# A change to a kernel

A Trainium2 kernel in Tile. Each change is traced through the code before it is run; then its result is given, and at the end why.

## The inputs

From the reference program:

~~~python
kernel_name = 'mk_flamingo_gated_d4_seqx_r8_c6f1cf'
~~~

The reference program's inputs, by name, type and shape:

~~~text
x: float32 [4, 256, 128]
ctx_1024: float32 [4, 256, 128]
mask_BxSxS2_bk0: bool [4, 256, 256]
g_xattn: float32 [4]
g_ffn: float32 [4]
L0_xattn_Wq: float32 [128, 128]
L0_xattn_Wk: float32 [128, 128]
L0_xattn_Wv: float32 [128, 128]
L0_xattn_Wo: float32 [128, 128]
L0_ffn_W_Q: float32 [128, 128]
L0_ffn_W_K: float32 [128, 128]
L0_ffn_W_O: float32 [128, 128]
L0_ffn_W_inv: float32 [128, 128]
L0_ffn_V_fwd: float32 [8, 128, 64]
L0_ffn_W_fwd: float32 [8, 128, 64]
L0_ffn_U_fwd: float32 [8, 128, 64]
L0_ffn_b_fwd: float32 [8, 128]
L0_ffn_V_inv: float32 [8, 128, 64]
L0_ffn_W_inv_exp: float32 [8, 128, 64]
L0_ffn_U_inv: float32 [8, 128, 64]
L0_ffn_b_inv: float32 [8, 128]
L0_ffn_router_w1: float32 [128, 128]
L0_ffn_router_b1: float32 [128]
L0_ffn_router_w2: float32 [8, 128]
L0_ffn_router_b2: float32 [8]
L0_ffn_alpha_bi: float32 []
L0_ffn_expert_bias: float32 [8]
L1_xattn_Wq: float32 [1024, 128]
L1_xattn_Wkv: float32 [2048, 128]
L1_xattn_Wo: float32 [128, 1024]
L1_xattn_nbias: float32 [1]
L1_ffn_centroids: float32 [8, 128]
L1_ffn_gamma: float32 [8, 128]
L1_ffn_beta: float32 [8, 128]
L1_ffn_W1: float32 [8, 512, 128]
L1_ffn_b1: float32 [8, 512]
L1_ffn_W2: float32 [8, 128, 512]
L1_ffn_b2: float32 [8, 128]
L2_ffn_kernel: float32 [128, 128]
L2_ffn_bias: float32 [128]
L2_ffn_a: float32 [128, 16]
L2_ffn_b: float32 [16, 128]
L3_xattn_ln_l_w: float32 [128]
L3_xattn_ln_l_b: float32 [128]
L3_xattn_ln_c_w: float32 [128]
L3_xattn_ln_c_b: float32 [128]
L3_xattn_Wq: float32 [128, 1024]
L3_xattn_Wkv: float32 [128, 2048]
L3_xattn_Wo: float32 [1024, 128]
L3_xattn_bo: float32 [128]
L3_ffn_gate_w: float32 [8, 128]
L3_ffn_gate_k: float32 [8, 128, 512]
L3_ffn_up_k: float32 [8, 128, 512]
L3_ffn_down_k: float32 [8, 512, 128]
L3_ffn_sh_gate: float32 [128, 256]
L3_ffn_sh_up: float32 [128, 256]
L3_ffn_sh_down: float32 [256, 128]
~~~

## The kernel

This version passes the check below. Parts that the changes do not touch are left out, as marked.

~~~python
import math
from contextlib import ExitStack
import numpy as np
import concourse.bass as bass
import concourse.tile as tile
from concourse import bass_isa, mybir
from concourse._compat import with_exitstack
from concourse.masks import make_identity
F32 = mybir.dt.float32
U8 = mybir.dt.uint8
I32 = mybir.dt.int32
AF = mybir.ActivationFunctionType
ALU = mybir.AluOpType
AX = mybir.AxisListType
P = 128
B, S, D = 4, 256, 128
T = S // P
G = 2
GT = G * T
GN = G * S
H = 16
E = 8
EPS = 1e-5
SCALE8 = 1.0 / math.sqrt(8.0)
FEATS, PAIRS, VALUES = 20, 7, 5
BLOCK = P
LATER = 40.0
ROUND = 12582912.0
@with_exitstack
def flamingo_kernel(ctx: ExitStack, tc: tile.TileContext, a: dict, out: bass.AP):
    nc = tc.nc
    const = ctx.enter_context(tc.tile_pool(name="const", bufs=1))
    wts = ctx.enter_context(tc.tile_pool(name="wts", bufs=1))
    work = ctx.enter_context(tc.tile_pool(name="work", bufs=2))
    small = ctx.enter_context(tc.tile_pool(name="small", bufs=4))
    dram = ctx.enter_context(tc.tile_pool(name="dram", bufs=2, space=bass.MemoryType.DRAM))
    psum = ctx.enter_context(tc.tile_pool(name="psum", bufs=2, space=bass.MemoryType.PSUM))
    def ps_mm(shape, name):
        return psum.tile(shape, F32, tag="mm", name=name, bufs=6)
    def ps_sum(shape, g, name):
        return psum.tile(shape, F32, tag=f"sum{g}", name=name, bufs=1)
    def ps_pair(name):
        return [ps_mm([P, 512], f"{name}_{i}") for i in range(2)]
    def feat(name):
        return work.tile([P, GN], F32, tag="feat", name=name, bufs=FEATS)
    def feat2(name):
        return feat(name).rearrange("p (c q) -> p c q", c=2)
    def pair(shape, name):
        return work.tile(shape, F32, tag="pr", name=name, bufs=PAIRS)
    def tokens(name):
        return work.tile([P, S], F32, tag="s1k", name=name, bufs=4)
# ... lines 52 to 63 left out
    def load(name, shape, src, tag=None):
# ... lines 65 to 73 left out
    def load_wide(i, src, down=False):
# ... lines 75 to 83 left out
    early = wts.tile([P, 7, D], F32, tag="small", name="early", bufs=1)
# ... lines 85 to 91 left out
    f0 = {n: load_early(2 + i, n) for i, n in enumerate(("L0f_WQT", "L0f_WKT", "L0f_WinvT", "L0f_WOT", "L0f_w1T"))}
# ... lines 93 to 105 left out
    ctx_tm = load("ctx_tm", [P, B, T, D], a["ctx"].rearrange("b (t p) d -> p b t d", p=P))
# ... lines 107 to 112 left out
    centT = load("centT", [P, E], a["L1f_centT"])
# ... lines 114 to 119 left out
    lnlw = load("lnlw", [P, 1], a["L3x_ln_l_w"])
    lnlb = load("lnlb", [P, 1], a["L3x_ln_l_b"])
    lncw = load("lncw", [P, 1], a["L3x_ln_c_w"])
    lncb = load("lncb", [P, 1], a["L3x_ln_c_b"])
    bo3 = load("bo3", [1, D], a["L3x_bo"])
    gwT = load("gwT", [P, E], a["L3f_gate_wT"])
    ident = const.tile([P, P], F32, name="ident")
# ... lines 127 to 157 left out
    nc.gpsimd.memset(neghalf, -0.5)
# ... lines 159 to 165 stand in the diff
    row8 = tokens("row8")[:, 0:P].rearrange("p (j e) -> p j e", j=4)
# ... lines 167 to 172 left out
        t = work.tile([P, T, H, 32], F32, tag="va", name=f"va_{name}", bufs=VALUES)
# ... lines 174 to 176 left out
    tg = const.tile([P, 8], F32, name="tg")
# ... lines 178 to 185 left out
    nc.vector.tensor_reduce(wmax, wk2, AX.X, ALU.max, apply_absolute_value=True)
# ... lines 187 to 192 left out
    wq2 = const.tile([P, D], F32, name="wq2")
# ... lines 194 to 223 stand in the diff
        o = feat(name)
        evac(o, pp)
        return o
    def attention8(batches, start, finish, layer):
        rows = [slice(32 * j, 32 * j + 32) for j in range(4)]
# ... lines 229 to 239 stand in the diff
                    for j, r in enumerate(rows):
                        nc.tensor.matmul(
                            self.sc[j][:, qt, :],
                            lhsT=self.qp[c // 2][r, c % 2, qt * P : (qt + 1) * P],
                            rhs=self.kp[c // 2][r, c % 2, :],
                            start=True,
                            stop=True,
# ... lines 247 to 258 stand in the diff
                nc.vector.tensor_tensor(self.qm[c // 2][:, c % 2, :], pm, self.qp[c // 2][:, c % 2, :], ALU.add)
            def weights(self, c):
                st = [ps_mm([P, T, S], f"st_{self.name}_{c}_{j}") for j in range(4)]
# ... lines 262 to 271 left out
                for n in range(2):
                    pw = pair([P, 2, T, S], f"pw_{self.name}_{c}_{n}")
                    for i in range(2):
                        nc.scalar.activation(pw[:, i], st[2 * n + i], AF.Exp, scale=SCALE8)
# ... lines 276 to 296 stand in the diff
                    pf = ps_mm([P, H, 32], f"pfo_{self.name}_{t}")
# ... lines 298 to 303 left out
                    nc.vector.reciprocal(rs[:, t, :], pf[:, :, 8])
# ... lines 305 to 346 stand in the diff
            for ci in range(2):
                c = 2 * cp + ci
# ... lines 349 to 352 left out
        def project(self, cp):
            self.qh[cp] = self.wide(self.wq, self.qT, cp, "qh")
            self.kh[cp] = self.wide(self.wkv, self.srcT, cp, "kh")
        def project_values(self, n):
            va = self.va[n] = work.tile([P, T, 8, 64], F32, tag="va", name=f"va_{self.name}_{n}", bufs=VALUES)
# ... lines 358 to 367 left out
        def scores(self, c):
# ... lines 369 to 378 left out
                    )
# ... lines 380 to 397 stand in the diff
                        ps[32 * k : 32 * k + 32, :],
                        lhsT=tri[:, P : P + 32],
                        rhs=pr[k // 2][:, k % 2, kt * S : (kt + 1) * S],
# ... lines 401 to 408 stand in the diff
            else:
                nc.vector.tensor_scalar(rs, ps, self.eps, None, ALU.add)
                nc.vector.reciprocal(rs, rs)
        def divide(self, cp):
            pb = ps_mm([P, 2, S], f"pb_{self.name}_{cp}")
            for ci in range(2):
                nc.tensor.matmul(pb[:, ci, :], lhsT=sel64[:, ci, :], rhs=self.rs[cp], start=True, stop=True)
            nc.vector.tensor_tensor(self.oT[cp], self.oT[cp], pb, ALU.mult)
        def output(self):
            pf = ps_mm([P, T, D], f"pf_{self.name}")
            for t in range(T):
                if self.bias is not None:
                    nc.tensor.matmul(pf[:, t, :], lhsT=ones, rhs=self.bias, start=True, stop=False)
                for c in range(8):
                    nc.tensor.matmul(
# ... lines 424 to 426 left out
                        start=(c == 0 and self.bias is None),
                        stop=(c == 7),
# ... lines 429 to 472 stand in the diff
        nc.vector.tensor_tensor(o, o, idx8, ALU.mult)
        first = small.tile([P, GT], F32, tag="first", name=f"first_{name}")
# ... lines 475 to 477 left out
    def softmax8(lg, n, name):
        m = small.tile([P, n], F32, tag="smm", name=f"smm_{name}")
# ... lines 480 to 485 stand in the diff
        nc.vector.tensor_tensor(lg, lg, s.unsqueeze(2).to_broadcast([P, n, E]), ALU.mult)
# ... lines 487 to 489 left out
    for layer, k in ((1, 1), (3, 2)):
        for g in range(B // G):
            t = dram.tile([blocks(k) * BLOCK, D], F32, tag=f"rows{layer}", name=f"rows_f{layer}_{g}")
            zeroed = nc.sync.dma_start(
                out=t.rearrange("(j p) d -> p j d", p=P), in_=zero.unsqueeze(1).to_broadcast([P, blocks(k), D])
# ... lines 495 to 502 stand in the diff
            self.xs = {}
            hot = hots[0]
            if len(hots) == 2:
                hot = small.tile([P, GT, E], F32, tag="hot12", name=f"hot_{name}", bufs=2)
# ... lines 507 to 509 left out
            for i in range(2):
                nc.tensor.matmul(
                    pc[:, i].rearrange("p t e -> p (t e)"),
                    lhsT=tri[:, i * P : (i + 1) * P],
                    rhs=hf,
# ... lines 515 to 520 stand in the diff
                nc.vector.tensor_tensor(cum[:, t + 1, :], pc[:, 1, t, :], cum[:, t, :], ALU.add)
            blk = small.tile([P, E], F32, tag="blk", name=f"blk_{name}", bufs=2)
# ... lines 523 to 528 stand in the diff
            nc.vector.tensor_reduce(first, bb, AX.X, ALU.add)
            nc.vector.scalar_tensor_tensor(blk, blk, float(BLOCK), first, ALU.mult, ALU.add)
# ... lines 531 to 534 left out
            for i, h in enumerate(hots):
                at = small.tile([P, GT, E], F32, tag="at", name=f"at_{name}_{i}", bufs=2)
                nc.vector.tensor_tensor(at, base, h, ALU.mult)
                sf = small.tile([P, GT], F32, tag="sf", name=f"sf_{name}_{i}", bufs=2)
                nc.vector.tensor_reduce(sf, at, AX.X, ALU.add)
                si = small.tile([P, GT], I32, tag="si", name=f"si_{name}_{i}", bufs=4)
# ... lines 541 to 546 stand in the diff
            )
            es = small.tile([1, 16], F32, tag="es", name=f"es_{name}", bufs=2)
# ... lines 549 to 554 stand in the diff
                    slots_of[self.name][0],
                    bass.IndirectOffsetOnAxis(ap=self.slots[i][:, t : t + 1], axis=0),
# ... lines 557 to 571 left out
        def fetch(self, j):
            k = min(self.n, j + 4)
            t = self.xs[j // 4] = feat(f"xs_{self.name}_{j}").rearrange("p (j d) -> p j d", j=4)
            read = nc.sync.dma_start(out=t[:, 0 : k - j, :], in_=self.rv[:, j:k, :])
            for w in self.writes:
                self.need(read, w)
        def expert(self, j, engines):
            return nc.values_load(
                self.experts[0:1, j : j + 1],
                engines=engines,
                min_val=0,
                max_val=E - 1,
                skip_runtime_bounds_check_because="a count of ones that was held to E - 1",
            )
        def run(self, width, weights, down_weights, turn, up, cost):
            name, n = self.name, self.n
# ... lines 588 to 610 stand in the diff
                        py, lhsT=h[:, f, :], rhs=wd[:, f * P : (f + 1) * P], start=(f == 0), stop=(f == 3)
                    )
                if j % 4 == 0:
                    ys[0] = feat(f"ys_{name}_{j}").rearrange("p (j d) -> p j d", j=4)
# ... lines 615 to 634 stand in the diff
                for t in range(GT):
# ... lines 636 to 640 left out
    def start0(b):
        cb = ctxT[:, b * S : (b + 1) * S]
        qp, kp = [feat2(f"qp0_{b}_{n}") for n in range(2)], [feat2(f"kp0_{b}_{n}") for n in range(2)]
        va = values8(f"a0_{b}")
        xT = tokens(f"xT0_{b}")
        def keys(n):
            pt = ps_mm([P, 2, S], f"pk0_{b}_{n}")
            for ci in range(2):
                nc.tensor.matmul(pt[:, ci, :], lhsT=wk0[:, 2 * n + ci, :], rhs=cb, start=True, stop=True)
            nc.scalar.activation(kp[n], pt, AF.Identity, bias=ones8)
        def queries(n):
            pt = ps_mm([P, 2, S], f"pq0_{b}_{n}")
            for ci in range(2):
                nc.tensor.matmul(pt[:, ci, :], lhsT=wq0[:, 2 * n + ci, :], rhs=xT, start=True, stop=True)
            nc.scalar.copy(qp[n], pt)
        def values():
            pv = ps_mm([P, T, H, 8], f"pv0_{b}")
            for t in range(T):
                nc.tensor.matmul(
                    pv[:, t].rearrange("p h e -> p (h e)"),
                    lhsT=cb[:, t * P : (t + 1) * P],
                    rhs=wv0,
                    start=True,
# ... lines 664 to 709 stand in the diff
            plg.rearrange("p r t e -> p (r t) e"),
# ... lines 711 to 719 stand in the diff
            for t in range(GT):
# ... lines 721 to 724 left out
            evac(w_, pw)
            wT.append(w_)
# ... lines 727 to 733 stand in the diff
                nc.sync.dma_start(
# ... lines 735 to 737 left out
        def products(n, wb):
# ... lines 739 to 742 left out
            pr = feat(f"f0pr_{g}_{n}")
# ... lines 744 to 748 left out
        po = ps_sum([P, GN], g, f"f0po_{g}")
# ... lines 750 to 753 left out
        behind = []
        for n in range(8):
            if n + 2 < 8:
                wbs.append(spread(n + 2))
            behind.append((n, products(n, wbs.pop(0))))
# ... lines 759 to 775 stand in the diff
            pr = pair([P, 2, 512], f"pr_{name}")
            for jj in range(2):
                nc.vector.scalar_tensor_tensor(pr[:, jj, :], sc[jj], 0.125, neg, ALU.mult, ALU.add)
# ... lines 779 to 809 stand in the diff
        for t in range(GT):
# ... lines 811 to 822 stand in the diff
            nc.vector.tensor_scalar(xT, pt, st[:, 516:517], st[:, 517:518], ALU.mult, ALU.add)
        def up(st, xT, name):
# ... lines 825 to 828 left out
            for f in range(4):
                bf = st[:, 512 + f : 513 + f]
                if f < 2:
                    nc.scalar.activation(h[:, f, :], pp[:, f, :], AF.Relu, bias=bf)
                else:
# ... lines 834 to 845 stand in the diff
        xpad = pair([P, T, 4, 4, 32], f"xpad_{b}")
        def keys(n):
            nc.gpsimd.dma_start(out=kp[n], in_=a["L2x_ctxT"][:, b, 2 * n : 2 * n + 2, :])
            nc.scalar.activation(kp[n], kp[n], AF.Identity, bias=ones8)
        def queries(n):
            pt = ps_mm([P, 2, S], f"pq2_{b}_{n}")
            for ci in range(2):
                for t in range(T):
                    nc.tensor.transpose(
                        pt[:, ci, t * P : (t + 1) * P], xpad[:, t, 2 * n + ci].rearrange("p j e -> p (j e)"), ident
                    )
# ... lines 857 to 882 stand in the diff
            nc.vector.tensor_scalar(pr[:, jj, :], sc[jj], 88.0, -88.0, ALU.min, ALU.max)
        nc.scalar.activation(pr, pr, AF.Exp, scale=0.125)
        return pr
    def affine_transposed(src, w, bias, name, tag):
        pt = ps_mm([P, S], f"pt_{name}")
        for t in range(T):
# ... lines 889 to 928 stand in the diff
        nc.vector.tensor_tensor(dst, pp[1], sl, ALU.mult)
    def feed3(g):
        r, xT, weight = groups3[g]
        hs = [feat(f"f3hs_{g}_{f}") for f in range(2)]
        for f in range(2):
            fs = slice(f * P, (f + 1) * P)
            pp = ps_pair(f"pp_f3sh_{g}_{f}")
# ... lines 936 to 942 stand in the diff
                nc.tensor.matmul(
                    py[:, t, :], lhsT=hs[f][:, t * P : (t + 1) * P], rhs=shared["shd"][:, f, :], start=(f == 0), stop=(f == 1)
# ... lines 945 to 951 stand in the diff
# ... lines 952 to 976 left out
# ... lines 977 to 986 stand in the diff
            late = wts.tile([P, 7, D], F32, tag="small", name="late", bufs=1)
            shared["shg"] = late[:, 0:2, :].rearrange("p c d -> p (c d)")
            shared["shu"] = late[:, 2:4, :].rearrange("p c d -> p (c d)")
            shared["shd"] = late[:, 4:6, :]
# ... lines 991 to 1020 stand in the diff
# ... lines 1021 to 1109 left out
~~~

## The check

Each version is built for the chip and then run in the instruction-level simulator with its race detector on. The run must end, and the outputs must be finite and agree with the reference within bounds. A version can fail by a data race, a semaphore race, a deadlock, NaN or inf, wrong values, a read of memory that it has not written, or a refusal by the build. The simulator fills memory that was never written with NaN and refuses most reads of bytes that still belong to an earlier tile. Tile gives a tile its slot at its first write; tiles of one tag take their slots in the order in which the code first writes them, while other ready work may be reordered; a deadlock over slots is found when the kernel is built.

## Change 1, to the kernel above

~~~diff
--- before.py
+++ after.py
@@ -159,7 +159,7 @@
     ones = const.tile([1, P], F32, name="ones")
     nc.gpsimd.memset(ones, 1.0)
     nmx = []
-    for i in range(2):
+    for i in range(4):
         t = const.tile([P, T, 4, 32], F32, name=f"nmx{i}")
         nc.gpsimd.memset(t, 0.0)
         nmx.append(t)
@@ -194,30 +194,54 @@
     nc.vector.tensor_scalar(wq2, wk2, rscale, ROUND, ALU.mult, ALU.add)
     nc.vector.tensor_scalar(wq2, wq2, ROUND, 7.0, ALU.subtract, ALU.min)
     nc.vector.tensor_scalar(wq2, wq2, -8.0, wscale, ALU.max, ALU.mult)
+    streams, now = [], [0.0]
+    class Stream:
+        def __init__(self, steps, later=0.0):
+            self.steps, self.at, self.done = steps, now[0] + later, False
+            streams.append(self)
+    def run_streams():
+        while streams:
+            s = min(streams, key=lambda s: s.at)
+            now[0] = s.at
+            cost = next(s.steps, None)
+            if cost is None:
+                s.done = True
+                streams.remove(s)
+            else:
+                s.at += cost
+    def joined(*others):
+        while not all(s.done for s in others):
+            yield 0.5
+    HOP = 0.7
     def layernorm(src, dst, name):
-        st = small.tile([P, T, 6], F32, tag="bnst", name=f"st_{name}")
-        mv = small.tile([P, T, 2], F32, tag="bnmv", name=f"mv_{name}")
-        for t in range(T):
+        n = src.shape[1]
+        st = small.tile([P, n, 6], F32, tag="bnst", name=f"st_{name}")
+        mv = small.tile([P, n, 2], F32, tag="bnmv", name=f"mv_{name}")
+        for t in range(n):
             nc.vector.bn_stats(st[:, t, :], src[:, t, :])
+        for t in range(n):
             nc.vector.bn_aggr(mv[:, t, :], st[:, t, :])
-        ve = small.tile([P, T], F32, tag="bnve", name=f"ve_{name}")
+        ve = small.tile([P, n], F32, tag="bnve", name=f"ve_{name}")
         nc.gpsimd.tensor_scalar(ve, mv[:, :, 1], EPS, None, ALU.add)
-        rs = small.tile([P, T], F32, tag="bnrs", name=f"rs_{name}")
+        rs = small.tile([P, n], F32, tag="bnrs", name=f"rs_{name}")
         nc.gpsimd.tensor_tensor(rs, ve, neghalf, ALU.pow)
-        for t in range(T):
+        yield 2.2
+        for t in range(n):
             o, i = dst(t), src[:, t, :]
             if len(o.shape) > 2:
                 i = i.rearrange("p (c j e) -> p c j e", c=4, j=4)
             nc.vector.tensor_scalar(o, i, mv[:, t, 0:1], rs[:, t : t + 1], ALU.subtract, ALU.mult)
+        yield HOP
     def normed(src, name, tag="ln"):
         o = work.tile([P, T, D], F32, tag=tag, name=name, bufs=4 if tag == "fe" else 2)
-        layernorm(src, lambda t: o[:, t, :], name)
+        yield from layernorm(src, lambda t: o[:, t, :], name)
         return o
     def transposed(dst, src, name):
         pt = ps_mm([P, S], f"pt_{name}")
         for t in range(T):
             nc.tensor.transpose(pt[:, t * P : (t + 1) * P], src[:, t, :], ident)
         evac(dst, pt)
+        yield HOP
     def project(w, src, name):
         pp = ps_mm([P, GN], f"pp_{name}")
         nc.tensor.matmul(pp, lhsT=w, rhs=src, start=True, stop=True)
@@ -229,11 +253,10 @@
         class Batch:
             def __init__(self, b):
                 self.b, self.name = b, f"a{layer}_{b}"
-                self.qp, self.kp, self.va, self.pieces = start(b)
+                self.qp, self.kp, self.va, steps = start(b)
+                self.begun = Stream(steps)
                 self.oT, self.qm = {}, {}
-            def begin(self, n):
-                for _ in range(min(n, len(self.pieces))):
-                    self.pieces.pop(0)()
+                self.nmx = nmx[2 * (b % 2) : 2 * (b % 2) + 2]
             def scores(self, c):
                 self.sc = [ps_mm([P, T, S], f"sc_{self.name}_{c}_{j}") for j in range(4)]
                 for qt in range(T):
@@ -247,12 +270,12 @@
                         )
             def maxima(self, c):
                 for j in range(4):
-                    nc.vector.tensor_reduce(nmx[c % 2][:, :, j, 8], self.sc[j], AX.X, ALU.max, negate=True)
+                    nc.vector.tensor_reduce(self.nmx[c % 2][:, :, j, 8], self.sc[j], AX.X, ALU.max, negate=True)
             def less_max(self, c):
                 pm = ps_mm([P, S], f"pm_{self.name}_{c}")
                 for t in range(T):
                     nc.tensor.transpose(
-                        pm[:, t * P : (t + 1) * P], nmx[c % 2][:, t].rearrange("p j e -> p (j e)"), ident
+                        pm[:, t * P : (t + 1) * P], self.nmx[c % 2][:, t].rearrange("p j e -> p (j e)"), ident
                     )
                 if c % 2 == 0:
                     self.qm[c // 2] = feat2(f"qm_{self.name}_{c}")
@@ -276,21 +299,21 @@
                     out.append(pw)
                 return out
             def values(self, c, pw):
-                if c % 2 == 0:
-                    self.po = ps_sum([P, 2, S], self.b // G, f"po_{self.name}_{c}")
+                po = ps_sum([P, S], self.b // G, f"po_{self.name}_{c}")
                 for kt in range(T):
                     for j, r in enumerate(rows):
                         nc.tensor.matmul(
-                            self.po[r, c % 2, :],
+                            po[r, :],
                             lhsT=self.va[:, kt, 4 * c + j, :],
                             rhs=pw[j // 2][:, j % 2, kt, :],
                             start=(kt == 0),
                             stop=(kt == T - 1),
                         )
-                if c % 2 == 1:
+                if c % 2 == 0:
                     self.oT[c // 2] = feat2(f"oTp_{self.name}_{c}")
-                    nc.scalar.copy(self.oT[c // 2], self.po)
-            def divided(self):
+                nc.scalar.copy(self.oT[c // 2][:, c % 2, :], po)
+            def finished(self):
+                yield HOP
                 o = tokens(f"o_{self.name}").rearrange("p (t h e) -> p t h e", t=T, h=H)
                 rs = small.tile([P, T, H], F32, tag="rs", name=f"rs_{self.name}")
                 for t in range(T):
@@ -305,42 +328,40 @@
                     nc.vector.tensor_tensor(
                         o[:, t], pf[:, :, 0:8], rs[:, t, :].unsqueeze(2).to_broadcast([P, H, 8]), ALU.mult
                     )
-                return o.rearrange("p t h e -> p t (h e)")
-        def after(a, c, pw):
-            a.values(c, pw)
-            if c == 3:
-                finish(a.b, a.divided())
-        a = Batch(batches[0])
-        for _ in range(len(a.pieces)):
-            a.begin(1)
-            yield 0.6
+                yield 1.3
+                yield from finish(self.b, o.rearrange("p t h e -> p t (h e)"))
+        a, following, behind, ends = Batch(batches[0]), None, None, []
+        yield from joined(a.begun)
         a.scores(0)
         a.maxima(0)
-        yield 3.0
-        behind, following = None, None
+        yield 2.0
         for n in range(4 * len(batches)):
             c, last = n % 4, n // 4 + 1 == len(batches)
-            if c == 1 and not last:
+            if c == 0 and not last:
                 following = Batch(batches[n // 4 + 1])
-            if following:
-                following.begin(2)
+            if c == 3 and not last:
+                yield from joined(following.begun)
             ahead = a if c < 3 else following
             a.less_max(c)
             if ahead:
                 ahead.scores((c + 1) % 4)
                 ahead.maxima((c + 1) % 4)
-            yield 1.2
+            yield 1.1
             if behind:
-                after(*behind)
+                behind[0].values(*behind[1:])
+                if behind[1] == 3:
+                    ends.append(Stream(behind[0].finished()))
             behind = (a, c, a.weights(c))
+            yield 1.8
             if c == 3:
                 a, following = following, None
-            yield 1.8
-        yield 1.5
-        after(*behind)
+        yield 1.0
+        behind[0].values(*behind[1:])
+        ends.append(Stream(behind[0].finished()))
+        yield from joined(*ends)
     class Heads64:
-        def __init__(self, b, name):
-            self.b, self.name = b, name
+        def __init__(self, b):
+            self.b = b
             self.prs, self.oT, self.rs, self.qh, self.kh, self.va = {}, {}, {}, {}, {}, {}
         def wide(self, w, src, cp, name):
             pp = ps_mm([P, 2, S], f"pw_{name}_{self.name}_{cp}")
@@ -380,18 +401,21 @@
             self.prs[c] = self.weigh(sc, f"{self.name}_{c}")
         def values(self, cp):
             po = ps_sum([P, 2, S], self.b // G, f"po_{self.name}_{cp}")
-            ps = ps_mm([P, S], f"ps_{self.name}_{cp}")
-            pr = [self.prs.pop(2 * cp + ci) for ci in range(2)]
             for ci in range(2):
                 for kt in range(T):
                     for jj in range(2):
                         nc.tensor.matmul(
                             po[64 * jj : 64 * jj + 64, ci, :],
                             lhsT=self.va[cp // 2][:, kt, 4 * (cp % 2) + 2 * ci + jj, :],
-                            rhs=pr[ci][:, jj, kt * S : (kt + 1) * S],
+                            rhs=self.prs[2 * cp + ci][:, jj, kt * S : (kt + 1) * S],
                             start=(kt == 0),
                             stop=(kt == T - 1),
                         )
+            self.oT[cp] = feat2(f"oT_{self.name}_{cp}")
+            nc.scalar.copy(self.oT[cp], po)
+        def sums(self, cp):
+            ps = ps_mm([P, S], f"ps_{self.name}_{cp}")
+            pr = [self.prs.pop(2 * cp + ci) for ci in range(2)]
             for kt in range(T):
                 for k in range(4):
                     nc.tensor.matmul(
@@ -401,8 +425,6 @@
                         start=(kt == 0),
                         stop=(kt == T - 1),
                     )
-            self.oT[cp] = feat2(f"oT_{self.name}_{cp}")
-            nc.scalar.copy(self.oT[cp], po)
             rs = self.rs[cp] = tokens(f"rs_{self.name}_{cp}")
             if self.eps is None:
                 nc.vector.reciprocal(rs, ps)
@@ -429,44 +451,47 @@
                     )
             nc.vector.scalar_tensor_tensor(x[self.b], pf, self.gate, x[self.b], ALU.mult, ALU.add)
     def attention64(batches, start, done):
-        a = start(batches[0])
-        a.project(0)
-        a.scores(0)
-        a.scores(1)
-        a.project_values(0)
-        yield 5.2
-        a.project_values(1)
-        behind, following = None, None
-        for n in range(4 * len(batches)):
-            cp, last = n % 4, n // 4 + 1 == len(batches)
-            if cp < 3:
-                a.project(cp + 1)
-                a.scores(2 * cp + 2)
-                a.scores(2 * cp + 3)
-            elif not last:
-                following.project(0)
-                following.scores(0)
-                following.scores(1)
-            yield 3.5
-            a.values(cp)
-            yield 2.6
-            if behind:
-                behind[0].divide(behind[1])
-                if behind[1] == 3:
-                    behind[0].output()
-                    yield from done(behind[0].b)
-            behind = (a, cp)
-            if cp == 1 and not last:
-                following = start(batches[n // 4 + 1])
-            if cp >= 2 and not last:
-                following.project_values(cp - 2)
-            if cp == 3:
-                a = following
-            yield 2.6
-        behind[0].divide(3)
-        behind[0].output()
-        yield 3.6
-        yield from done(behind[0].b)
+        hs = [Heads64(b) for b in batches]
+        begun, ends = {}, []
+        steps = [(h, cp) for h in hs for cp in range(4)]
+        def at(n):
+            return steps[n] if 0 <= n < len(steps) else None
+        def ended(h):
+            yield HOP
+            h.output()
+            yield 3.6 + HOP
+            yield from done(h.b)
+        for n in range(-2, len(steps) + 1):
+            if n == -2 or (n % 4 == 0 and n // 4 + 1 < len(hs)):
+                h = hs[0 if n == -2 else n // 4 + 1]
+                begun[h] = Stream(start(h))
+            two, one, this, past = at(n + 2), at(n + 1), at(n), at(n - 1)
+            if two and two[1] == 0:
+                yield from joined(begun[two[0]])
+            if one:
+                one[0].scores(2 * one[1])
+                yield 0.9
+            if two:
+                two[0].project(two[1])
+                yield 1.7
+            if this:
+                this[0].values(this[1])
+                yield 1.3
+            if one:
+                one[0].scores(2 * one[1] + 1)
+                yield 0.9
+            if this:
+                this[0].sums(this[1])
+                yield 0.9
+            if one and one[1] % 2 == 0:
+                one[0].project_values(one[1] // 2)
+                yield 1.7
+            if past:
+                past[0].divide(past[1])
+                yield 0.9
+                if past[1] == 3:
+                    ends.append(Stream(ended(past[0])))
+        yield from joined(*ends)
     def first_is_max(s, m, name):
         o = small.tile([P, GT, E], F32, tag="hot", name=f"hot_{name}")
         nc.vector.tensor_tensor(o, s, m.unsqueeze(2).to_broadcast([P, GT, E]), ALU.is_equal)
@@ -480,6 +505,7 @@
         nc.vector.tensor_reduce(m, lg, AX.X, ALU.max)
         nc.vector.tensor_tensor(lg, lg, m.unsqueeze(2).to_broadcast([P, n, E]), ALU.subtract)
         nc.scalar.activation(lg, lg, AF.Exp)
+        yield 1.0
         s = small.tile([P, n], F32, tag="sms", name=f"sms_{name}")
         nc.vector.tensor_reduce(s, lg, AX.X, ALU.add)
         nc.vector.reciprocal(s, s)
@@ -495,8 +521,10 @@
             )
             slots_of[f"f{layer}_{g}"] = t, zeroed
     class Routed:
-        def __init__(self, hots, src, g, name):
+        def __init__(self, g, name):
             self.name, self.g = name, g
+        def assign(self, hots, src):
+            name = self.name
             n = self.n = blocks(len(hots))
             rows, zeroed = slots_of[name]
             self.rv = rows.rearrange("(j p) d -> p j d", p=P)
@@ -515,6 +543,7 @@
                     start=True,
                     stop=True,
                 )
+            yield HOP
             cum = small.tile([P, GT + 1, E], F32, tag="cum", name=f"cum_{name}", bufs=2)
             nc.vector.memset(cum[:, 0, :], 0.0)
             for t in range(GT):
@@ -523,6 +552,7 @@
             nc.vector.tensor_scalar(blk, cum[:, GT, :], 0.5 * BLOCK - 0.5, 1.0 / BLOCK, ALU.add, ALU.mult)
             nc.vector.tensor_scalar(blk, blk, ROUND, None, ALU.add)
             nc.vector.tensor_scalar(blk, blk, ROUND, None, ALU.subtract)
+            yield 1.5
             bb = small.tile([P, E, E], F32, tag="bb", name=f"bb_{name}", bufs=2)
             nc.vector.tensor_tensor(bb, below, blk.unsqueeze(1).to_broadcast([P, E, E]), ALU.mult)
             first = small.tile([P, E], F32, tag="first8", name=f"first_{name}", bufs=2)
@@ -541,6 +571,7 @@
                 nc.vector.tensor_copy(si, sf)
                 self.slots.append(si)
                 self.moves += [(i, t, src) for t in range(GT)]
+            yield 1.5
             ef = small.tile([1, 16, E], F32, tag="ef", name=f"ef_{name}", bufs=2)
             nc.vector.scalar_tensor_tensor(
                 ef, nth, float(BLOCK), blk[0:1].unsqueeze(1).to_broadcast([1, 16, E]), ALU.mult, ALU.is_ge
@@ -549,6 +580,7 @@
             nc.vector.tensor_reduce(es, ef, AX.X, ALU.add)
             self.experts = small.tile([1, 16], I32, tag="ei", name=f"ei_{name}", bufs=2)
             nc.vector.tensor_scalar(self.experts, es, float(E - 1), None, ALU.min)
+            yield from self.dispatch()
         def dispatch(self):
             for i, t, src in self.moves:
                 write = nc.gpsimd.indirect_dma_start(
@@ -588,23 +620,26 @@
             back = dram.tile([n * BLOCK, D], F32, tag=f"back{len(self.slots)}", name=f"back_{name}")
             bv = back.rearrange("(j p) d -> p j d", p=P)
             ys = {}
+            wds = {}
+            def ask(j):
+                if j >= n:
+                    return
+                e = self.expert(j, [mybir.EngineType.SP])
+                wd = wds[j] = work.tile([P, 512], F32, tag="wd", name=f"wd_{name}_{j}", bufs=4)
+                nc.sync.dma_start(out=wd, in_=down_weights[bass.ds(e, 1), :, :].rearrange("o p n -> (o p) n"))
+                if j % 4 == 2 and j + 2 < n:
+                    self.fetch(j + 2)
             def before(j):
-                if j % 4 == 0 and j + 4 < n:
-                    self.fetch(j + 4)
-                e = self.expert(j, [mybir.EngineType.SP])
-                wd = work.tile([P, 512], F32, tag="wd", name=f"wd_{name}_{j}", bufs=4)
-                nc.sync.dma_start(out=wd, in_=down_weights[bass.ds(e, 1), :, :].rearrange("o p n -> (o p) n"))
                 e = self.expert(j, [mybir.EngineType.DVE])
                 st = pair([P, width], f"st_{name}_{j}")
                 nc.vector.tensor_copy(st, weights[:, bass.ds(e, 1), 0:width].rearrange("p o n -> p (o n)"))
                 pt = ps_mm([P, P], f"pt_{name}_{j}")
-                turned = nc.tensor.transpose(pt, self.xs[j // 4][:, j % 4, :], ident)
-                if j == 0:
-                    tc.keep_in_program_order(turned)
+                nc.tensor.transpose(pt, self.xs[j // 4][:, j % 4, :], ident)
                 xT = work.tile([P, P], F32, tag="xT", name=f"xT_{name}_{j}", bufs=3)
                 turn(xT, st, pt)
-                return st, xT, wd
-            def down(j, h, wd):
+                return st, xT
+            def down(j, h):
+                wd = wds.pop(j)
                 py = ps_sum([P, D], self.g, f"py_{name}_{j}")
                 for f in range(4):
                     nc.tensor.matmul(
@@ -615,20 +650,23 @@
                 nc.scalar.copy(ys[0][:, j % 4, :], py)
                 if j % 4 == 3 or j == n - 1:
                     nc.sync.dma_start(out=bv[:, j // 4 * 4 : j + 1, :], in_=ys[0][:, 0 : j % 4 + 1, :])
-            self.fetch(0)
-            yield 4.0
+            ask(0)
+            ask(1)
+            yield 1.0
             ready, behind = before(0), None
+            yield 2.0
             for j in range(n):
-                st, xT, wd = ready
+                st, xT = ready
+                ask(j + 2)
                 if j + 1 < n:
                     ready = before(j + 1)
                 h = up(st, xT, f"{name}_{j}")
                 if behind:
                     down(*behind)
-                behind = (j, h, wd)
+                behind = (j, h)
                 yield cost
             down(*behind)
-            yield 3.0
+            yield 4.0
             self.out = []
             for i, si in enumerate(self.slots):
                 y = feat(f"yg_{name}_{i}").rearrange("p (t d) -> p t d", t=GT)
@@ -664,46 +702,57 @@
                     stop=True,
                 )
             evac(va[:, :, :, 0:8], pv)
-        def turn():
-            transposed(xT, normed(x[b], f"x0a_{b}"), f"x0_{b}")
-        return qp, kp, va, [turn, lambda: keys(0), values, lambda: queries(0), lambda: keys(1), lambda: queries(1)]
+        def steps():
+            keys(0)
+            xn = yield from normed(x[b], f"x0a_{b}")
+            yield from transposed(xT, xn, f"x0_{b}")
+            queries(0)
+            yield 1.0
+            values()
+            yield 0.4
+            keys(1)
+            yield 0.9
+            queries(1)
+            yield 0.9
+        return qp, kp, va, steps()
     def finish0(b, o):
         oT = tokens(f"oT0_{b}")
-        transposed(oT, o, f"o0_{b}")
+        yield from transposed(oT, o, f"o0_{b}")
         pf = ps_mm([P, T, D], f"pf0_{b}")
         for t in range(T):
             nc.tensor.matmul(pf[:, t, :], lhsT=oT[:, t * P : (t + 1) * P], rhs=wo0, start=True, stop=True)
         nc.vector.scalar_tensor_tensor(x[b], pf, tg[:, 0:1], x[b], ALU.mult, ALU.add)
+        yield 1.2
     def feed0(g):
         xT = feat(f"f0x_{g}")
         cT = feat(f"f0c_{g}")
         pc = ps_mm([P, GN], f"f0pc_{g}")
         for i in range(G):
-            xn = normed(x[G * g + i], f"x0f_{g}_{i}")
-            transposed(xT[:, i * S : (i + 1) * S], xn, f"f0_{g}_{i}")
+            xn = yield from normed(x[G * g + i], f"x0f_{g}_{i}")
+            yield from transposed(xT[:, i * S : (i + 1) * S], xn, f"f0_{g}_{i}")
             nc.tensor.matmul(pc[:, i * S : (i + 1) * S], lhsT=xn[:, 0, :], rhs=tri, start=True, stop=False)
             nc.tensor.matmul(
                 pc[:, i * S + P : (i + 1) * S], lhsT=xn[:, 1, :], rhs=tri[:, 0:P], start=False, stop=True
             )
+        q0 = project(f0["L0f_WQT"], xT, f"f0q_{g}")
         evac(cT, pc)
-        yield 2.0
-        q0 = project(f0["L0f_WQT"], xT, f"f0q_{g}")
+        yield 1.4
+        k0 = project(f0["L0f_WKT"], cT, f"f0k_{g}")
         qs = [q0, project(f0["L0f_WinvT"], q0, f"f0iq_{g}")]
-        yield 0.9
-        k0 = project(f0["L0f_WKT"], cT, f"f0k_{g}")
+        yield 1.4
         ks = [k0, project(f0["L0f_WinvT"], k0, f"f0ik_{g}")]
-        yield 0.9
         plg = ps_mm([P, 2, GT, E], f"f0lg_{g}")
         for br in range(2):
             ph = ps_mm([P, GN], f"f0ph_{g}_{br}")
             nc.tensor.matmul(ph, lhsT=f0["L0f_w1T"], rhs=qs[br], start=True, stop=True)
             hT = feat(f"f0h_{g}_{br}")
             nc.scalar.activation(hT, ph, AF.Gelu, bias=b1c0)
+            yield 1.5
             for t in range(GT):
                 nc.tensor.matmul(
                     plg[:, br, t, :], lhsT=hT[:, t * P : (t + 1) * P], rhs=w2T0, start=True, stop=True
                 )
-            yield 1.2
+        yield HOP
         lg = small.tile([P, 2 * GT, E], F32, tag="lg", name=f"f0w_{g}")
         nc.vector.tensor_tensor(
             lg,
@@ -711,9 +760,9 @@
             rbias0.unsqueeze(1).to_broadcast([P, 2 * GT, E]),
             ALU.add,
         )
-        softmax8(lg, 2 * GT, f"f0_{g}")
+        yield from softmax8(lg, 2 * GT, f"f0_{g}")
         nc.vector.tensor_scalar(lg[:, GT:, :], lg[:, GT:, :], alpha0, None, ALU.mult)
-        yield 3.0
+        yield 1.0
         wT, wdv = [], []
         for br in range(2):
             pw = ps_mm([E, GN], f"f0pw_{g}_{br}")
@@ -727,7 +776,7 @@
             wd = dram.tile([E, GN], F32, tag="wd", name=f"f0wd_{g}_{br}")
             nc.sync.dma_start(out=wd, in_=w_)
             wdv.append(wd.rearrange("(c h) n -> h c n", h=2))
-        yield 3.0
+        yield 6.0
         def spread(n):
             wb = feat(f"f0wb_{g}_{n}")
             for h in range(2):
@@ -759,17 +808,22 @@
             if len(behind) > 3:
                 summed(*behind.pop(0))
             yield 2.6
+        yield 2.0
         for args in behind:
             summed(*args)
+            yield 0.9
         oT = feat(f"f0o_{g}")
         evac(oT, po)
+        yield HOP
         pf = ps_mm([P, GT, D], f"f0pf_{g}")
         for t in range(GT):
             nc.tensor.matmul(pf[:, t, :], lhsT=oT[:, t * P : (t + 1) * P], rhs=f0["L0f_WOT"], start=True, stop=True)
         for t in range(GT):
             xt = x[G * g + t // T][:, t % T, :]
             nc.vector.scalar_tensor_tensor(xt, pf[:, t, :], gn0[:, t % T : t % T + 1], xt, ALU.mult, ALU.add)
-    def start1(b):
+        yield 1.2
+    def start1(a):
+        b = a.b
         neg = work.tile([P, 512], F32, tag="neg", name=f"neg_{b}")
         nc.vector.tensor_scalar(neg, maskT[:, b].rearrange("p t q -> p (t q)"), -1e32, None, ALU.mult)
         def sparse(sc, name):
@@ -779,31 +833,37 @@
             nc.scalar.activation(pr, pr, AF.Relu, bias=nb1)
             nc.gpsimd.tensor_tensor(pr, pr, pr, ALU.mult)
             return pr
-        a = Heads64(b, f"a1_{b}")
+        a.name = f"a1_{b}"
         a.weigh, a.eps, a.wq, a.wkv, a.wo, a.bias, a.gate = sparse, 1e-32, wq1, wkv1, wo1, None, tg[:, 1:2]
         a.srcT = ctxT[:, b * S : (b + 1) * S]
-        xn = normed(x[b], f"x1a_{b}")
+        xn = yield from normed(x[b], f"x1a_{b}")
         a.qT = work.tile([P, S], F32, tag="qT", name=f"xT1_{b}")
-        transposed(a.qT, xn, f"x1_{b}")
-        return a
+        yield from transposed(a.qT, xn, f"x1_{b}")
     groups1, groups3 = {}, {}
+    normed1, normed3 = {}, {}
+    def prepare1(b):
+        fe = yield from normed(x[b], f"x1f_{b}", tag="fe")
+        feT = tokens(f"f1x_{b}")
+        yield from transposed(feT, fe, f"f1x_{b}")
+        psc = ps_mm([P, T, E], f"f1sc_{b}")
+        for t in range(T):
+            nc.tensor.matmul(psc[:, t, :], lhsT=feT[:, t * P : (t + 1) * P], rhs=centT, start=True, stop=True)
+        yield HOP
+        sc = small.tile([P, T, E], F32, tag="lgb", name=f"f1s_{b}")
+        nc.vector.tensor_copy(sc, psc)
+        ne = yield from normed(fe, f"x1n_{b}", tag="ne")
+        normed1[b] = fe, ne, sc
     def route1(g):
-        fe, feT = [], feat(f"f1x_{g}")
+        fe, ne, scs = zip(*(normed1[G * g + i] for i in range(G)))
+        sc = small.tile([P, GT, E], F32, tag="lg", name=f"f1s_{g}")
         for i in range(G):
-            f = normed(x[G * g + i], f"x1f_{g}_{i}", tag="fe")
-            transposed(feT[:, i * S : (i + 1) * S], f, f"f1x_{g}_{i}")
-            fe.append(f)
-        ne = [normed(f, f"x1n_{g}_{i}", tag="ne") for i, f in enumerate(fe)]
-        psc = ps_mm([P, GT, E], f"f1sc_{g}")
-        for t in range(GT):
-            nc.tensor.matmul(psc[:, t, :], lhsT=feT[:, t * P : (t + 1) * P], rhs=centT, start=True, stop=True)
-        sc = small.tile([P, GT, E], F32, tag="lg", name=f"f1s_{g}")
-        nc.vector.tensor_copy(sc, psc)
+            nc.vector.tensor_copy(sc[:, i * T : (i + 1) * T, :], scs[i])
         m = small.tile([P, GT], F32, tag="smm", name=f"f1m_{g}")
         nc.vector.tensor_reduce(m, sc, AX.X, ALU.max)
         hot = first_is_max(sc, m, f"f1_{g}")
-        r = Routed([hot], lambda t: ne[t // T][:, t % T, :], g, f"f1_{g}")
-        yield from r.dispatch()
+        yield 0.5
+        r = Routed(g, f"f1_{g}")
+        yield from r.assign([hot], lambda t: ne[t // T][:, t % T, :])
         al = small.tile([P, GT], F32, tag="al", name=f"f1al_{g}")
         nc.scalar.activation(al, m, AF.Sigmoid)
         pw = ps_mm([E, GN], f"f1pw_{g}")
@@ -811,12 +871,15 @@
             nc.tensor.matmul(pw[:, t * P : (t + 1) * P], lhsT=hot[:, t, :], rhs=ident, start=True, stop=True)
         hotT = feat(f"f1hT_{g}")[0:E, :]
         evac(hotT, pw)
+        yield 1.5
         pb = ps_mm([P, GT, D], f"f1pb_{g}")
         for t in range(GT):
             nc.tensor.matmul(pb[:, t, :], lhsT=hotT[:, t * P : (t + 1) * P], rhs=b2r, start=True, stop=True)
         acc = work.tile([P, GT, D], F32, tag="acc", name=f"f1acc_{g}")
         nc.vector.tensor_copy(acc, pb)
         groups1[g] = (r, fe, al, acc)
+        r.fetch(0)
+        yield 4.0
     def feed1(g):
         r, fe, al, acc = groups1[g]
         def turn(xT, st, pt):
@@ -834,12 +897,13 @@
                     nc.vector.tensor_scalar(h[:, f, :], pp[:, f, :], bf, 0.0, ALU.add, ALU.max)
             return h
         yield from r.run(518, shared["we1"], a["L1f_down"], turn, up, 1.9)
-        tc.keep_in_program_order(nc.vector.tensor_tensor(acc, acc, r.out[0], ALU.add))
+        nc.vector.tensor_tensor(acc, acc, r.out[0], ALU.add)
         for t in range(GT):
             ft = fe[t // T][:, t % T, :]
             xt = x[G * g + t // T][:, t % T, :]
             nc.vector.scalar_tensor_tensor(acc[:, t, :], acc[:, t, :], al[:, t : t + 1], ft, ALU.mult, ALU.add)
             nc.vector.scalar_tensor_tensor(xt, acc[:, t, :], tg[:, 5:6], xt, ALU.mult, ALU.add)
+        yield 1.5
     def start2(b):
         qp, kp = [feat2(f"qp2_{b}_{n}") for n in range(2)], [feat2(f"kp2_{b}_{n}") for n in range(2)]
         va = values8(f"a2_{b}")
@@ -857,26 +921,35 @@
             nc.scalar.copy(qp[n], pt)
         def values():
             nc.gpsimd.tensor_copy(va[:, :, :, 0:8], ctx_tm[:, b].rearrange("p t (h e) -> p t h e", e=8))
-        def pad():
+        def steps():
+            keys(0)
             nc.gpsimd.memset(xpad, 0.0)
-            layernorm(x[b], lambda t: xpad[:, t, :, :, 0:8], f"x2a_{b}")
-        return qp, kp, va, [pad, lambda: keys(0), values, lambda: queries(0), lambda: keys(1), lambda: queries(1)]
+            yield from layernorm(x[b], lambda t: xpad[:, t, :, :, 0:8], f"x2a_{b}")
+            queries(0)
+            values()
+            yield 1.2
+            keys(1)
+            queries(1)
+            yield 1.2
+        return qp, kp, va, steps()
     def finish2(b, o):
         nc.vector.scalar_tensor_tensor(x[b], o, tg[:, 2:3], x[b], ALU.mult, ALU.add)
-        xn = normed(x[b], f"x2f_{b}")
+        xn = yield from normed(x[b], f"x2f_{b}")
         xT = tokens(f"xT2_{b}")
-        transposed(xT, xn, f"x2_{b}")
+        yield from transposed(xT, xn, f"x2_{b}")
         pz = ps_mm([16, S], f"pz_{b}")
         nc.tensor.matmul(pz, lhsT=wa2, rhs=xT, start=True, stop=True)
         z = work.tile([17, S], F32, tag="z", name=f"z_{b}", bufs=1)
         nc.gpsimd.memset(z, 1.0)
         evac(z[0:16, :], pz)
+        yield 1.2
         pf = ps_mm([P, T, D], f"pf2_{b}")
         for t in range(T):
             ts = slice(t * P, (t + 1) * P)
             nc.tensor.matmul(pf[:, t, :], lhsT=xT[:, ts], rhs=wq2, start=True, stop=False)
             nc.tensor.matmul(pf[:, t, :], lhsT=z[:, ts], rhs=wb2, start=False, stop=True)
         nc.vector.scalar_tensor_tensor(x[b], pf, tg[:, 6:7], x[b], ALU.mult, ALU.add)
+        yield 1.7
     def clipped_exp(sc, name):
         pr = pair([P, 2, 512], f"pr_{name}")
         for jj in range(2):
@@ -889,40 +962,52 @@
             nc.tensor.transpose(pt[:, t * P : (t + 1) * P], src[:, t, :], ident)
         o = work.tile([P, S], F32, tag=tag, name=name)
         nc.vector.tensor_scalar(o, pt, w, bias, ALU.mult, ALU.add)
+        yield HOP
         return o
-    def start3(b):
-        h = Heads64(b, f"a3_{b}")
-        h.weigh, h.eps, h.wq, h.wkv, h.wo, h.bias, h.gate = clipped_exp, None, shared["wq"], shared["wkv"], shared["wo"], bo3, tg[:, 3:4]
-        cn = normed(ctx_tm[:, b], f"c3_{b}")
-        h.srcT = affine_transposed(cn, lncw, lncb, f"cT3_{b}", "cT")
-        xl = normed(x[b], f"x3a_{b}")
-        ll = normed(xl, f"x3l_{b}")
-        h.qT = affine_transposed(ll, lnlw, lnlb, f"lT3_{b}", "qT")
-        return h
+    def start3(h):
+        b = h.b
+        h.name = f"a3_{b}"
+        h.weigh, h.eps, h.bias, h.gate = clipped_exp, None, bo3, tg[:, 3:4]
+        h.wq, h.wkv, h.wo = shared["wq"], shared["wkv"], shared["wo"]
+        xl = yield from normed(x[b], f"x3a_{b}")
+        ll = yield from normed(xl, f"x3l_{b}")
+        h.qT = yield from affine_transposed(ll, lnlw, lnlb, f"lT3_{b}", "qT")
+        cn = yield from normed(ctx_tm[:, b], f"c3_{b}")
+        h.srcT = yield from affine_transposed(cn, lncw, lncb, f"cT3_{b}", "cT")
+    def prepare3(b):
+        g, i = b // G, b % G
+        if i == 0:
+            xTs[g] = feat(f"f3x_{g}")
+        xT = xTs[g][:, i * S : (i + 1) * S]
+        xn = yield from normed(x[b], f"x3f_{b}", tag="ne")
+        yield from transposed(xT, xn, f"f3_{b}")
+        plg = ps_mm([P, T, E], f"f3lg_{b}")
+        for t in range(T):
+            nc.tensor.matmul(plg[:, t, :], lhsT=xT[:, t * P : (t + 1) * P], rhs=gwT, start=True, stop=True)
+        yield HOP
+        sc = small.tile([P, T, E], F32, tag="lgb", name=f"f3s_{b}")
+        nc.vector.tensor_copy(sc, plg)
+        yield from softmax8(sc, T, f"f3_{b}")
+        normed3[b] = xn, sc
+    xTs = {}
     def route3(g):
-        xT = feat(f"f3x_{g}")
-        xs = []
+        xs, scs = zip(*(normed3[G * g + i] for i in range(G)))
+        sc = small.tile([P, GT, E], F32, tag="lg", name=f"f3s_{g}")
         for i in range(G):
-            xn = normed(x[G * g + i], f"x3f_{g}_{i}", tag="ne")
-            transposed(xT[:, i * S : (i + 1) * S], xn, f"f3_{g}_{i}")
-            xs.append(xn)
-        plg = ps_mm([P, GT, E], f"f3lg_{g}")
-        for t in range(GT):
-            nc.tensor.matmul(plg[:, t, :], lhsT=xT[:, t * P : (t + 1) * P], rhs=gwT, start=True, stop=True)
-        sc = small.tile([P, GT, E], F32, tag="lg", name=f"f3s_{g}")
-        nc.vector.tensor_copy(sc, plg)
-        softmax8(sc, GT, f"f3_{g}")
+            nc.vector.tensor_copy(sc[:, i * T : (i + 1) * T, :], scs[i])
         m = small.tile([P, GT], F32, tag="top", name=f"f3m_{g}")
         nc.vector.tensor_reduce(m, sc, AX.X, ALU.max)
         hot1 = first_is_max(sc, m, f"f3a_{g}")
         rest = small.tile([P, GT, E], F32, tag="rest", name=f"f3r_{g}")
         nc.vector.scalar_tensor_tensor(rest, hot1, -2.0, sc, ALU.mult, ALU.add)
+        yield 1.5
         m2 = small.tile([P, GT], F32, tag="top", name=f"f3m2_{g}")
         nc.vector.tensor_reduce(m2, rest, AX.X, ALU.max)
         hot2 = first_is_max(rest, m2, f"f3b_{g}")
-        r = Routed([hot1, hot2], lambda t: xs[t // T][:, t % T, :], g, f"f3_{g}")
-        groups3[g] = (r, xT, (m, m2))
-        yield from r.dispatch()
+        yield 1.0
+        r = Routed(g, f"f3_{g}")
+        groups3[g] = (r, xTs[g], (m, m2))
+        yield from r.assign([hot1, hot2], lambda t: xs[t // T][:, t % T, :])
     def gated(dst, pp, name):
         sl = feat(f"sl_{name}")
         nc.scalar.activation(sl, pp[0], AF.Silu)
@@ -936,7 +1021,7 @@
             nc.tensor.matmul(pp[0], lhsT=shared["shg"][:, fs], rhs=xT, start=True, stop=True)
             nc.tensor.matmul(pp[1], lhsT=shared["shu"][:, fs], rhs=xT, start=True, stop=True)
             gated(hs[f], pp, f"f3sh_{g}_{f}")
-        yield 3.5
+            yield 1.8
         py = ps_mm([P, GT, D], f"py_f3s_{g}")
         for t in range(GT):
             for f in range(2):
@@ -945,7 +1030,8 @@
                 )
         acc = work.tile([P, GT, D], F32, tag="acc", name=f"f3acc_{g}")
         nc.scalar.copy(acc, py)
-        yield 6.0
+        r.fetch(0)
+        yield 4.0
         def turn(xT, st, pt):
             nc.vector.tensor_copy(xT, pt)
         def up(st, xT, name):
@@ -977,10 +1063,10 @@
     shared = {}
     def chain(g):
         batches = [G * g + i for i in range(G)]
-        def done(route):
-            return lambda b: route(g) if b == batches[-1] else ()
-        yield from attention8(batches, start0, finish0, 0)
-        yield 4.0
+        if g == 0:
+            yield from joined(*[Stream(attention8([b], start0, finish0, 0), 4.0 * b) for b in batches])
+        else:
+            yield from attention8(batches, start0, finish0, 0)
         yield from feed0(g)
         if g == 1:
             shared["we1"] = expert_weights("we1", 518, a["L1f_experts"])
@@ -991,30 +1077,24 @@
             nc.sync.dma_start(out=shared["shg"], in_=a["L3f_sh_gate"])
             nc.sync.dma_start(out=shared["shu"], in_=a["L3f_sh_up"])
             nc.sync.dma_start(out=shared["shd"], in_=a["L3f_sh_down"].rearrange("(c p) d -> p c d", p=P))
-        yield 4.0
-        yield from attention64(batches, start1, done(route1))
+        yield from attention64(batches, start1, prepare1)
         if g == 1:
             shared["wq"] = load("wq3", [P, 1024], a["L3x_Wq"], tag="xwq")
             shared["wkv"] = load("wkv3", [P, 2048], a["L3x_Wkv"], tag="xwkv")
             shared["wo"] = load("wo3", [P, 8, D], a["L3x_Wo"].rearrange("(c p) d -> p c d", p=P), tag="xwo")
-        yield 8.0
+        yield from route1(g)
         yield from feed1(g)
         if g == 1:
             shared["we3"] = expert_weights("we3", 1024, a["L3f_experts"])
-        yield 4.0
         yield from attention8(batches, start2, finish2, 2)
-        yield 4.0
-        yield from attention64(batches, start3, done(route3))
+        yield from attention64(batches, start3, prepare3)
+        yield from route3(g)
         yield from feed3(g)
-    def weave(streams):
-        while streams:
-            s = min(streams, key=lambda s: s[0])
-            cost = next(s[1], None)
-            if cost is None:
-                streams.remove(s)
-            else:
-                s[0] += cost
-    weave([[LATER * g, chain(g)] for g in range(B // G)])
+    ET = mybir.EngineType
+    with tc.manual_schedule(engines={ET.PE, ET.DVE, ET.Activation, ET.SP}):
+        for g in range(B // G):
+            Stream(chain(g), LATER * g)
+        run_streams()
 def _laid_out(i):
     n = {k: np.asarray(v) for k, v in i.items()}
     def heads(w):
~~~

### Trace

1. The diff, hunk by hunk.
 - `nmx`: 2 to 4 const tiles.
 - `Stream`, `run_streams`, `joined`: a virtual clock over generators. `layernorm`, `normed`, `transposed` become generators; `layernorm` takes `n = src.shape[1]`.
 - `Batch`: starts a `begun` stream, takes two `nmx` by `b % 2`; `values` uses one `po` of [P, S] per c; `finished` is a stream.
 - `Heads64`: `values` split into `values` and `sums`; `attention64` becomes a staggered loop, n from -2 to 8.
 - `softmax8`, `Routed`, `run`: yields added, `assign` separated, `ask` prefetches `wd` (tag "wd", 4 slots), `keep_in_program_order` dropped.
 - feed0, start1, start2, finish2, start3: yields. New `prepare1`, `prepare3` with tag "lgb"; route1 and route3 gather them.
 - chain: group 0 runs its two layer-0 batches in parallel; PE, DVE, Activation and SP go under `manual_schedule`.

2. `layernorm`. `nc.gpsimd.tensor_tensor(rs, ve, neghalf, ALU.pow)` has SBUF operands, so GpSimd is legal. Sources are `x[b]`, `ctx_tm[:, b]` and `fe`, each T long, so n = 2 as before. `mv` and `rs` stay live over `yield 2.2`, in four-slot tags. Nothing unwritten is read.

3. `nmx`. Does any maximum get overwritten before `less_max` reads it? Chain 0 in layer 0 runs b = 0 on tiles 0, 1 and b = 1 on tiles 2, 3. Chain 1 reuses both pairs. Chain 0's b = 1 stream: starts at 4, start0 costs 2.2+0.7+0.7+1.0+0.4+0.9+0.9 = 6.8, so the 0.5 polls see it at 11.0. Then 2.0, four trips of 2.9 to 24.6, and 1.0. Chain 1 starts at 40, after that. In layer 2 one chain uses them for about 31 units, less than the lag of step 5. The zero columns come from the widened memset loop over four tiles. Closed.

4. PSUM. `po = ps_sum([P, S], ...)` is 1 KiB, written and copied inside one `values` call, so parallel batches of group 0 alternate whole on `sum0`. Each j writes rows 32j, its own quadrant, with `start` at kt = 0. In `Heads64.values` the two ci groups share a bank in order, each finished before the next begins, so the `has_written` clearing described in the Trainium skill (PSUM) hits only finished columns. For "mm" (6): `scores` and `weights` take 4 and consume them in the same call. Tiles held over yields are feed0's `pc` or `plg`, prepare's `psc` or `plg`, and `assign`'s `pc`. By the clock at most about two coincide with an attention8 call: 4 + 2 = 6. It fits.

5. Slots written and last read on DVE matter here, since DVE, like PE, Activation and SP, now runs in written order: a write on DVE ahead of the reader that must free its slot would block for ever. "neg" is such a tag, default 2 slots, written and read on DVE. Is neg_3 written before neg_1's last read? The lag comes first. Chain 0's layer-0 attention: 25.6 from step 3, plus `finished` 0.7+1.3+0.7+1.2 = 3.9 to 29.5, polled at 29.6 and by the outer join at 30.0. Chain 1: 40, joined at 47.0, 49.0, eight trips to 72.2, 73.2, 77.1, polled at 77.2. feed0 is the same for both, so T1 - T0 is about 47.2.

6. In attention64, n = -2 joins at 4.0 (start1 costs 3.6), and the projection brings 5.7. n = -1 adds 0.9+1.7+0.9+1.7, giving 10.9. At n = 0 the next head's stream starts, so neg_3 is written at T1+10.9 = T0+58.1. Chain 0's trips: n = 0 costs 5.7 (16.6), n = 1 8.3 (24.9), n = 2 6.6 (31.5), n = 3 8.3 (39.8), n = 4 6.6 (46.4), n = 5 8.3 (54.7). At n = 6 `two` is None, so the second `scores` comes after 0.9+1.3, at T0+56.9. That is neg_1's last read, 1.2 units before neg_3. neg_2 at T0+47.2 follows neg_0's last read at T0+28.8. The order holds, with a thin margin.

7. Pairs (7). One attention64 holds at most 4 `pr`, between the second `scores` and `sums`. Chain 0's last such window is T0+56.9 to 57.8; chain 1's first second-`scores` at n = 0 is T1+14.8 = T0+62.0. The 8-tile overlap does not occur. Attention64 beside layer-2 attention8 is 4 + 2 `pw` + 1 `xpad` = 7, exactly the pool.

8. "wd" (4). At loop j = 1, `ask(3)` makes 0, 1, 2, 3 live; `down(0)` follows in that trip. At j = 2, `ask(4)` finds 0 released. At the last trip `ask` returns early on `j >= n`. `fetch(4)` comes in `ask(2)` at j = 0, before `before(4)` at j = 3. `fetch(0)` is called in route1 and feed3 after `assign` has dispatched, and `self.need(read, w)` ties it to the writes.

9. "ne" (2). Does chain 1's ne wait on chain 0's? Chain 0's second prepare ends near T0+76 and its dispatch is a few units later; chain 1's first ne comes near T0+103. "fe" has 4 slots for four batches. "ln" (2): start3 holds `xl` into `ll`, using both; another chain's "ln" tile is freed by PE transposes, which can run past a waiting DVE. The exact interleaving there is not fully countable, as yields in left-out lines are unseen.

10. Names. `shared["we1"]` is set after chain 1's feed0, at T1; chain 0's feed1 reads it near T0+91. `shared["wq"]` is set near T1+76 = T0+123; chain 0's start3 follows feed1 (n blocks at 1.9) and about 40 units of attention8, later than that. `a.name` is set in start1 and start3 before `project`, because of `joined(begun[...])`. `normed1` and `normed3` fill before route1 and route3 through `joined(*ends)`. No KeyError appears.

11. feat (20). Attention64 holds about 4 `qh`/`kh` plus 5 `oT`; feed0 beside it holds 4 q/k, 2 to 3 `wb` and 4 products, about 20. The left-out lines keep this from being exact; feed0's products are freed by PE sums rather than DVE. A slot cycle remains possible but is not shown.

12. Weighing. No data hazard or unwritten read was found; the remaining danger is a slot cycle under the fixed order. The riskiest access is neg_3's write, which the clock puts after neg_1's last read by 1.2 units. The forecast is a pass, with deadlock as the chief alternative.

Verdict before the run: it passes the check (chance of passing: 69 in 100).

### Result

The version passed the check. It also gave the right result on a Trainium2 chip.

## Why change 1 passed

A near version deadlocked:

~~~text
DeadlockException: Deadlock detected!
Tile z_1_4407 (needed by I-4408, InstMemset from kernel.py::944) is waiting for a slot of tag 'z' of pool 'work' (bufs=1); all of that tag's slots are held by z_0_4182.
Tile po_a0_0_2_568 (needed by I-569, InstMatmult from kernel.py::306) is waiting for a slot of tag 'sum0' of pool 'psum' (bufs=1); all of that tag's slots are held by po_a0_1_0_537.
If the tiles on a line above must be live at the same time, raise bufs= for their tag or give some of them another tag.
  line 1187, in kernel: with tile.TileContext(nc) as tc:
~~~

From that version to this one:

~~~diff
--- before.py
+++ after.py
@@ -300,10 +300,9 @@
                 return out
             def values(self, c, pw):
-                if c % 2 == 0:
-                    self.po = ps_sum([P, 2, S], self.b // G, f"po_{self.name}_{c}")
+                po = ps_sum([P, S], self.b // G, f"po_{self.name}_{c}")
                 for kt in range(T):
                     for j, r in enumerate(rows):
                         nc.tensor.matmul(
-                            self.po[r, c % 2, :],
+                            po[r, :],
                             lhsT=self.va[:, kt, 4 * c + j, :],
                             rhs=pw[j // 2][:, j % 2, kt, :],
@@ -311,7 +310,7 @@
                             stop=(kt == T - 1),
                         )
-                if c % 2 == 1:
+                if c % 2 == 0:
                     self.oT[c // 2] = feat2(f"oTp_{self.name}_{c}")
-                    nc.scalar.copy(self.oT[c // 2], self.po)
+                nc.scalar.copy(self.oT[c // 2][:, c % 2, :], po)
             def finished(self):
                 yield HOP
~~~

The place most easily broken is the group-0 accumulator. `ps_sum` gives tag `sum0` one slot, and `chain(0)` runs its two layer-0 batches as parallel streams, with PE held to written order by `manual_schedule`. By the yields, batch 0 calls `values(0..3)` at 13.0, 15.9, 18.8 and 21.6, and batch 1 at 17.0, 19.9, 22.8 and 25.6.

The near version created `self.po` at even c and copied it only at odd c. `po_a0_1_0` was therefore first written at 17.0 and complete only at 19.9, while `po_a0_0_2` needed the slot at 18.8. PE waits there, and the matmuls that would finish and free `po_a0_1_0` stand behind it. The message names exactly that waiter and that holder.

In this version `po = ps_sum([P, S], ...)` and `nc.scalar.copy(self.oT[c // 2][:, c % 2, :], po)` sit in one call, so no other batch's matmul is written between first write and last read. The `z` line of the message is likely a consequence: `z_0` has its readers on the stalled PE.

The rule, that a tag with bufs=1 has one slot and a new tile waits while another holds it, comes from the code and the message. The near version yields no program, so nothing of it reaches a chip.

The trace in hindsight. The forecast was right. Step 4 decided it: `po` is "written and copied inside one `values` call, so parallel batches of group 0 alternate whole on `sum0`". That is the line that separates the two versions, though step 12 named neg_3 as the riskiest access instead. One statement of step 4 is false: `scores` does not consume its four "mm" tiles in the same call. `maxima` reads them in the next call, with no yield between, so the count stands. Step 2's list of `layernorm` sources leaves out `xl` of `start3`, which is also T long, so n = 2 holds there too. The conclusions of the other steps hold. The recounts agree: T1 - T0 of 47.2, neg_3 at T0+58.1 against neg_1's last read at T0+56.9, and 7 pairs in the overlap counted. Step 4's "at most about two" for "mm", step 9 on "ln" and step 11 on "feat" rested on estimates or left-out lines. The passing build settles that no slot cycle exists in those tags. The tag `z` was not examined.

To carry over. When two generators are interleaved on an engine held to written order, check each tag with bufs=1 that both use: every tile's first write and last read should fall between two yields, or the clock should keep the other stream's first write out of that span, unless nothing that frees the tile stands behind that write; otherwise, as the message says, raise bufs or give some of the tiles another tag.
